# A change to a kernel

A Trainium2 kernel in raw Bass. Each change is traced through the code before it is run; then its result is given, and at the end why.

## The inputs

From the reference program:

~~~python
kernel_name = 'mk_flamingo_gated_d1_seqx_r8_32e749'
~~~

The reference program's inputs, by name, type and shape:

~~~text
x: float32 [16, 256, 128]
ctx_1024: float32 [16, 64, 128]
mask_1x1xSxS2_ik0: int32 [1, 1, 256, 64]
g_xattn: float32 [1]
g_ffn: float32 [1]
L0_xattn_wq: float32 [128, 128]
L0_xattn_bq: float32 [128]
L0_xattn_wk: float32 [128, 128]
L0_xattn_bk: float32 [128]
L0_xattn_wv: float32 [128, 128]
L0_xattn_bv: float32 [128]
L0_xattn_wo: float32 [128, 128]
L0_xattn_bo: float32 [128]
L0_ffn_router_w: float32 [128, 8]
L0_ffn_router_b: float32 [8]
L0_ffn_w1: float32 [8, 128, 1024]
L0_ffn_b1: float32 [8, 1024]
L0_ffn_w2: float32 [8, 512, 128]
L0_ffn_b2: float32 [8, 128]
~~~

## The kernel

This version passes the check below. Parts that the changes do not touch are left out, as marked.

~~~python
from contextlib import ExitStack
import concourse.bass as bass
from concourse import mybir
ALU = mybir.AluOpType
ACT = mybir.ActivationFunctionType
AX = mybir.AxisListType
F32 = mybir.dt.float32
F32R = mybir.dt.float32r
BF16 = mybir.dt.bfloat16
I32 = mybir.dt.int32
P = 128
MASKED = -(2.0 ** 100)
def need(eng, sem, value):
    if isinstance(value, int) and value <= 0:
        return
    eng.wait_ge(sem, value)
def gated_xattn_moe(nc, x, ctx_in, mask, g_xattn, g_ffn, wq, bq, wk, bk, wv, bv, wo, bo,
                    router_w, router_b, w1, b1, w2, b2, out):
    B, S, D = x.shape
    C = ctx_in.shape[1]
    H = 16
    DK = D // H
    E = router_w.shape[1]
    F2 = w1.shape[2]
    F = F2 // 2
    FB = F // P
    TB = S // P
    T = B * TB
    N = B * S
    G = 4
    HG = H // G
    SLOT = P // G
    H2 = H // 2
    PAIRS = H // 2
    SCALE = float(DK) ** -0.5
    EPS = 1e-5
    CH = 4
    CT = T // CH
    FP = B // 2
    ROW = 2 * D + 8
    REGION = N + P
    FT = T + E - 1
    SPARE = FT - T
    ROWS = E * REGION + SPARE * P
    NO_TOKEN = 2 * N
    GT = 4 * TB
    GROUPS = [(0, 3), (3, 6), (6, 9), (9, 11), (11, 13), (13, 16)]
    LAST_GROUP = len(GROUPS) - 1
    EARLY = 3
    ET = GROUPS[EARLY][1] * TB
    T1 = (ET * P - E * (P - 1)) // P
    T2 = FT - T1
    routed_by = {}
    for n, (b0, b1_) in enumerate(GROUPS):
        for b in range(b0, b1_):
            routed_by[b] = n
    LATE = B - 4
    logits_at = {b: b + (3 if b < LATE else 2) for b in range(B)}
    choose_at = [logits_at[b_end - 1] for b0, b_end in GROUPS]
    place_at = [n + 1 for n in choose_at]
    choose_at[LAST_GROUP] = place_at[LAST_GROUP] = B + 9
    routed = nc.dram_tensor("routed_rows", (ROWS, ROW), F32, kind="Internal").ap()
    pad_block = routed[E * REGION:E * REGION + P, :].rearrange("(a b) r -> a (b r)", a=16)
    out_rows = out.rearrange("b s d -> (b s) d")
    with ExitStack() as stack:
        def sb(name, shape, dt=F32):
            return stack.enter_context(nc.sbuf_tensor("sb_" + name, shape, dt))
        def sem(name):
            return stack.enter_context(nc.semaphore(name))
        ident = sb("ident", [P, P])
        identb = sb("identb", [P, P], BF16)
        before = sb("before", [P, P], BF16)
        ones_b = sb("ones_b", [P, P], BF16)
        head_of_row = sb("head_of_row", [P, H])
        head4 = sb("head4", [P, HG])
        head8 = sb("head8", [P, H2])
        of_slot = sb("of_slot", [P, SLOT])
        of_head = sb("of_head", [P, HG])
        shift_cols = sb("shift_cols", [P, 2, P], BF16)
        key_cols = sb("key_cols", [P, P], BF16)
        v_one = sb("v_one", [P, 2 * 32])
        rev_expert = sb("rev_expert", [P, E])
        rev_int = sb("rev_int", [P, E], I32)
        region0 = sb("region0", [P, E])
        region_int = sb("region_int", [P, E], I32)
        region_first = sb("region_first", [P, E])
        minus_half = sb("minus_half", [P, CT])
        pad_rows = sb("pad_rows", [P, ROW])
        w_q = sb("w_q", [P, D])
        w_k = sb("w_k", [P, D])
        w_v = sb("w_v", [P, D])
        w_vp = sb("w_vp", [P, D])
        w_o = sb("w_o", [P, D])
        w_r = sb("w_r", [P, E])
        b_q = sb("b_q", [P, 1])
        b_k = sb("b_k", [P, 1])
        b_v = sb("b_v", [P, 1])
        b_vb = sb("b_vb", [P, P])
        b_o = sb("b_o", [P, D])
        bo_g = sb("bo_g", [P, D])
        b_r = sb("b_r", [P, E])
        gates = sb("gates", [P, 2])
        tanh_g = sb("tanh_g", [P, 2])
        w_1 = sb("w_1", [P, E, F2])
        w_2 = sb("w_2", [P, E, FB, D])
        b2_g = sb("b2_g", [P, E, D])
        b1_in_rows = sb("b1_in_rows", [E * F2 // P, P])
        b1T = sb("b1T", [P, E, F2 // P])
        xr = sb("xr", [P, T, ROW])
        ctx_sb = sb("ctx_sb", [P, B // 2, D])
        early = sb("early", [P, 4096])
        k4 = sb("k4", [P, B, HG, C])
        k8 = sb("k8", [P, B, H2, C], BF16)
        v_st = sb("v_st", [P, B, G, 64])
        mask_i = sb("mask_i", [P, TB, C], I32)
        mask_b = sb("mask_b", [P, TB, 2, C], BF16)
        maskT = sb("maskT", [P, S], BF16)
        stats = sb("stats", [P, CT, 6])
        mv1 = sb("mv1", [P, T, 2])
        rstd1 = sb("rstd1", [P, T])
        nmr1 = sb("nmr1", [P, T])
        neg1 = sb("neg1", [P, CT])
        ve1 = sb("ve1", [P, CT])
        qT = sb("qT", [P, B, S])
        qm = sb("qm", [P, B, S], BF16)
# ... lines 126 to 153 left out
        NR = T1
# ... lines 155 to 179 left out
        def bank(name, n=1):
            return stack.enter_context(nc.psum_tensor("ps_" + name, [P, n * 512], F32))
# ... lines 182 to 213 left out
        route_dve, onehot_ready, rank_psum, rank_read, region_ready, pos_ready, scattered = (
            sem(n) for n in ("route_dve", "onehot_ready", "rank_psum", "rank_read", "region_ready", "pos_ready", "scattered"))
# ... lines 216 to 224 left out
        W_IN = 8 * 16
        W_PARTS = 4
        W_BIG = (2 * W_PARTS + 1) * 16
        IDENT = 2
        CONSTANTS = 14
        FIRST, LAST = -2, B + 3
        def up_bank(k):
            return (psA[:, 0:512], psB[3][:, :])[k]
        def gate_bank(k):
            return (psA[:, 512:1024], psB[2][:, :])[k]
        def turn2_bank(b):
            return psB[1] if b < B - 2 else psB[0]
        def rank_bank(n):
            return psB[2] if n < LAST_GROUP else psB[0]
        def has(b):
            return 0 <= b < B
        block = stack.enter_context(nc.Block())
        @block.sync
        def _(sp):
# ... lines 244 to 270 left out
            def fetch(u, k):
                need(sp, stored[k], 16 * u)
                r = sp.value_load(tile_row[0:1, bass.ds(NR * u + k, 1)], min_val=0, max_val=ROWS - P)
                sp.dma_start(fr[:, k, :], routed[bass.ds(r, P), :]).then_inc(row_in[k], 16)
            sp.wait_ge(shift_psum, B)
            sp.wait_ge(scattered1, 16 * ET)
            sp.wait_ge(table1_ready, 2)
            for t in range(T1):
# ... lines 279 to 281 left out
            for e in range(E):
                r = sp.value_load(pad_i[0:1, e:e + 1], min_val=0, max_val=ROWS - P)
                sp.dma_start(routed[bass.ds(r, P), :].rearrange("(a b) r -> a (b r)", a=16), pad_block).then_inc(padded, 16)
            sp.wait_ge(scattered, 16 * (T - ET))
            sp.wait_ge(padded, 16 * E)
            sp.wait_ge(table_ready, 2)
            for t in range(T1, FT):
                fetch(t // NR, t % NR)
        @block.gpsimd
        def _(pool):
            pool.memset(ident[:, :], 0.0).then_inc(const_pool, 1)
            pool.wait_ge(const_pool, 1)
            pool.affine_select(out=ident[:, :], in_=ident[:, :], compare_op=ALU.not_equal, fill=1.0,
                               base=0, pattern=[[-1, P]], channel_multiplier=1).then_inc(const_pool, 1)
            pool.memset(before[:, :], 1.0).then_inc(const_pool, 1)
            pool.memset(pad_rows[:, :], 0.0).then_inc(const_pool, 1)
            pool.wait_ge(const_pool, 4)
            pool.affine_select(out=before[:, :], in_=before[:, :], compare_op=ALU.is_gt, fill=0.0,
                               base=0, pattern=[[1, P]], channel_multiplier=-1).then_inc(const_pool, 1)
            pool.iota(pad_rows[:, 2 * D:2 * D + 1].bitcast(I32), [[0, 1]], base=NO_TOKEN,
                      channel_multiplier=1).then_inc(const_pool, 1)
            pool.memset(ones_b[:, :], 1.0).then_inc(const_pool, 1)
            pool.memset(zero_e[:, :], 0.0).then_inc(const_pool, 1)
            pool.memset(minus_half[:, :], -0.5).then_inc(const_pool, 1)
            pool.iota(rev_int[:, :], [[-1, E]], base=E, channel_multiplier=0).then_inc(const_pool, 1)
            pool.iota(region_int[:, :], [[REGION, E]], base=0, channel_multiplier=0).then_inc(const_pool, 1)
            pool.iota(tile_i[:, :, :], [[P, T2], [0, E]], base=0, channel_multiplier=0).then_inc(const_pool, 1)
            pool.memset(xr[:, :, 2 * D:], 0.0).then_inc(const_pool, 1)
            pool.wait_ge(const_pool, 13)
            pool.iota(xr[:, :, 2 * D:2 * D + 1].bitcast(I32), [[P, T], [0, 1]], base=0,
                      channel_multiplier=1).then_inc(const_pool, 1)
            def rstd(c):
                t0, t1 = c * CT, (c + 1) * CT
                pool.wait_ge(stats_done, 2 * CT * (c + 1))
                need(pool, rstd_ready, 2 * c)
                pool.tensor_scalar(neg1[:, :], mv1[:, t0:t1, 0], -1.0, None, ALU.mult).then_inc(rstd_step, 1)
                pool.tensor_scalar(ve1[:, :], mv1[:, t0:t1, 1], EPS, None, ALU.add).then_inc(rstd_step, 1)
                pool.wait_ge(rstd_step, 2 * c + 2)
                pool.tensor_tensor(rstd1[:, t0:t1], ve1[:, :], minus_half[:, :], ALU.pow).then_inc(rstd_ready, 1)
                pool.wait_ge(rstd_ready, 2 * c + 1)
                pool.tensor_tensor(nmr1[:, t0:t1], neg1[:, :], rstd1[:, t0:t1], ALU.mult).then_inc(rstd_ready, 1)
            for c in range(CH):
                rstd(c)
            def add_bias(b):
                pool.wait_ge(bo_ready, 1)
                need(pool, t_psum, b // 2 + 1)
                pool.tensor_tensor(xr[:, b * TB:(b + 1) * TB, 0:D], xr[:, b * TB:(b + 1) * TB, 0:D],
                                   bo_g[:, None, :].to_broadcast([P, TB, D]), ALU.add).then_inc(xb_ready, 1)
            def scatter(t):
                b = t // TB
                pool.wait_ge(pos_ready, routed_by[b] + 1)
                pool.wait_ge(h_ready, t + 1)
                pool.wait_ge(const_pool, CONSTANTS)
                pool.indirect_dma_start(
                    routed[:, :], bass.IndirectOffsetOnAxis(ap=pos[:, t:t + 1], axis=0),
                    xr[:, t, :], None, bounds_check=ROWS - 1, oob_is_err=True)\
                    .then_inc(scattered1 if t < ET else scattered, 16)
            def rstd_2(b):
                par = b % 2
                pool.wait_ge(mv2_ready, TB * (b + 1))
                need(pool, h_ready, TB * (b - 1))
                need(pool, rstd2_ready, 2 * b)
                pool.tensor_scalar(neg2[:, :], mv2[:, par, :, 0], -1.0, None, ALU.mult).then_inc(rstd2_step, 1)
                pool.tensor_scalar(ve2[:, :], mv2[:, par, :, 1], EPS, None, ALU.add).then_inc(rstd2_step, 1)
                pool.wait_ge(rstd2_step, 2 * b + 2)
                pool.tensor_tensor(rstd2[:, par, :], ve2[:, :], minus_half[:, 0:TB], ALU.pow).then_inc(rstd2_ready, 1)
                pool.wait_ge(rstd2_ready, 2 * b + 1)
                pool.tensor_tensor(nmr2[:, par, :], neg2[:, :], rstd2[:, par, :], ALU.mult).then_inc(rstd2_ready, 1)
            ready, sent, biased = 0, 0, 0
            while biased < 2:
                add_bias(biased)
                biased += 1
            for i in range(1, B):
                rstd_2(i - 1)
                for n, (b0, b_end) in enumerate(GROUPS):
                    if place_at[n] == i and n <= EARLY:
                        ready = b_end * TB
                room = 3
                while sent < ready and room:
                    scatter(sent)
                    sent += 1
                    room -= 1
                while biased < min(3 * i + 3, B):
                    add_bias(biased)
                    biased += 1
                if i == 6:
                    pool.wait_ge(w_big, W_BIG)
                    pool.wait_ge(tanh_done, 1)
                    pool.tensor_scalar(b2_g[:, :, :].rearrange("p e d -> p (e d)"),
                                       b2_g[:, :, :].rearrange("p e d -> p (e d)"), tanh_g[:, 1:2], None, ALU.mult)\
                        .then_inc(b2_ready, 1)
            while sent < ready:
                scatter(sent)
                sent += 1
            def residual(t):
                e = pool.value_load(tile_expert[0:1, t:t + 1], min_val=0, max_val=E - 1)
                k = t % NR
                pool.wait_ge(row_in[k], 16 * (t // NR + 1))
                pool.tensor_tensor(fr[:, k, 0:D], fr[:, k, 0:D],
                                   b2_g[:, bass.ds(e, 1), :].rearrange("p o d -> p (o d)"), ALU.add).then_inc(res_ready, 1)
            def store(t):
                u, k = t // NR, t % NR
                pool.wait_ge(fo_ready[k], u + 1)
                pool.indirect_dma_start(
                    out_rows, bass.IndirectOffsetOnAxis(ap=fr[:, k, 2 * D:2 * D + 1].bitcast(I32), axis=0),
                    fo[:, k, :], None, bounds_check=N - 1, oob_is_err=False).then_inc(stored[k], 16)
            pool.wait_ge(table1_ready, 2)
            pool.wait_ge(b2_ready, 1)
            residual(0)
            residual(1)
            scatter(ET)
            scatter(ET + 1)
            rstd_2(B - 1)
            for t in range(FT):
                if t + 2 == T1:
                    pool.wait_ge(table_ready, 2)
                if t + 2 < FT:
                    residual(t + 2)
                if t == 0:
                    scatter(ET + 2)
                    scatter(ET + 3)
                elif 6 <= t < 9:
                    scatter(ET + 4 + 2 * (t - 6))
                    scatter(ET + 5 + 2 * (t - 6))
                elif 9 <= t < 12:
                    store(2 * t - 13)
                    store(2 * t - 12)
                else:
                    store(t - 1)
            store(FT - 1)
            for k in range(NR):
                pool.wait_ge(stored[k], 16 * ((FT + NR - 1 - k) // NR))
        @block.scalar
        def _(act):
            act.dma_start(mask_i[:, :, :], mask.rearrange("a b (t p) c -> p (a b t) c", p=P)).then_inc(mask_sem, 16)
            act.dma_start(b_k[:, :], bk.rearrange("(d o) -> d o", o=1)).then_inc(wk_sem, 16)
            act.dma_start(w_q[:, :], wq).then_inc(wqk_sem, 16)
            act.dma_start(b_q[:, :], bq.rearrange("(d o) -> d o", o=1)).then_inc(wqk_sem, 16)
            def values_in(c):
                act.wait_ge(v_psum, c + 1)
                act.wait_ge(v_zero, 6)
                for half in range(2):
                    r0 = C * half
                    act.activation(v_st[r0:r0 + C, 4 * c:4 * c + 4, :, 16:48]
                                   .rearrange("p b g (k h d) -> p (b g) k h d", h=2, d=DK)[:, :, :, half, :],
                                   psB[c][r0:r0 + C, :].rearrange("p (n k h d) -> p n k h d", k=2, h=2, d=DK)
                                   [:, :, :, half, :], ACT.Copy).then_inc(v_ready, 1)
            def normalize(j):
                act.wait_ge(rstd_ready, 2 * (j // 2) + 2)
                need(act, t_psum, j - 1)
                for k in range(1, 4, 2):
                    t = 4 * j + k
                    act.activation(xh[:, j % 2, k, :], xr[:, t, 0:D], ACT.Identity, bias=nmr1[:, t:t + 1],
                                   scale=rstd1[:, t:t + 1]).then_inc(xh_act, 1)
            def turn_out(j):
                act.wait_ge(t_psum, j + 1)
                need(act, q_psum, j - 1)
                act.activation(turned[:, j % 2, :], (psO, psY)[j % 2][:, :], ACT.Copy).then_inc(t_evac, 1)
            def queries(j):
                act.wait_ge(q_psum, j + 1)
                act.activation(qT[:, 2 * j:2 * j + 2, :].rearrange("p b s -> p (b s)"),
                               psA[:, (j % 2) * 512:(j % 2 + 1) * 512], ACT.Identity, bias=b_q[:, 0:1]).then_inc(q_ready, 1)
            def keys8(h):
                act.wait_ge(k_evac, 1)
                act.wait_ge(const_dve, 4)
                act.activation(k8[:, :, h, :], kT[:, :, :], ACT.Copy, scale=head8[:, h:h + 1]).then_inc(k8_ready, 1)
            act.wait_ge(ctx_psum, 2)
            act.activation(ctxT[:, 8:16, :, :],
                           psY[:, :].rearrange("p (b c) -> p b c", b=8)[:, :, None, :].to_broadcast([P, 8, 2, C]), ACT.Copy).then_inc(ctx_evac1, 1)
            act.wait_ge(wk_sem, 32)
            act.wait_ge(k_psum, 1)
            act.activation(kT[:, :, :].rearrange("p b c -> p (b c)"), psA[:, :], ACT.Identity, bias=b_k[:, 0:1])\
                .then_inc(k_evac, 1)
            act.wait_ge(wqk_sem, 32)
            keys8(0)
            normalize(0)
            normalize(1)
            for j in range(FP):
                turn_out(j)
                if j >= 1:
                    queries(j - 1)
                if j + 2 < FP:
                    normalize(j + 2)
                if j < 3:
                    keys8(j + 1)
                if j >= 2 and j < 6:
                    values_in(j - 2)
                if j == 4:
                    act.wait_ge(w_in, W_IN)
                    act.activation(tanh_g[:, :], gates[:, :], ACT.Tanh).then_inc(tanh_done, 1)
            queries(FP - 1)
            def exps(i):
                need(act, pv_done, i)
                for g in range(G):
                    act.wait_ge(b_psum, G * i + g + 1)
                    act.activation(pT[:, g, :, :].rearrange("p a s -> p (a s)"), psB[g][:, :], ACT.Exp, scale=SCALE)\
                        .then_inc(p_ready, 1)
            def norm2(b):
                par = b % 2
                act.wait_ge(rstd2_ready, 2 * b + 2)
                for k in range(TB):
                    t = TB * b + k
                    act.activation(xr[:, t, D:2 * D], xr[:, t, 0:D], ACT.Identity, bias=nmr2[:, par, k:k + 1],
                                   scale=rstd2[:, par, k:k + 1]).then_inc(h_ready, 1)
            def logits_out(b):
                act.wait_ge(lg_psum, b + 1)
                act.activation(lg_raw[:, TB * b:TB * (b + 1), :].rearrange("p t e -> p (t e)"), psB[0][:, 0:TB * E], ACT.Copy)\
                    .then_inc(lg_ready, 1)
            def turn2_out(b):
                act.wait_ge(t2_psum, b + 1)
                need(act, lg_psum, b - 1)
                act.activation(h2T[:, b % 2, :], turn2_bank(b)[:, 0:S], ACT.Copy).then_inc(t2_evac, 1)
            def shifts(b):
                act.wait_ge(shift_psum, b + 1)
                need(act, b_psum, G * (b - 1))
                act.activation(sm[:, b % 2, :], psY16[:, 0:S], ACT.Copy).then_inc(sm_ready, 1)
            for i in range(FIRST, B - 1):
                if has(i):
                    exps(i)
                if has(i - 3) and logits_at[i - 3] == i:
                    logits_out(i - 3)
                if has(i - 2):
                    turn2_out(i - 2)
                if has(i - 2) and logits_at[i - 2] == i:
                    logits_out(i - 2)
                if has(i - 1):
                    norm2(i - 1)
                if has(i + 1):
                    shifts(i + 1)
            def weights(t):
                k = t % 2
                e = act.value_load(tile_expert[0:1, t:t + 1], min_val=0, max_val=E - 1)
                need(act, a_psum2, t - 1)
                act.activation(w_1s[:, k, 0:F], w_1[:, bass.ds(e, 1), 0:F].rearrange("p o f -> p (o f)"), ACT.Copy)\
                    .then_inc(w1_act, 1)
            def rows(t):
                k = t % 2
                act.wait_ge(fx_psum, t + 1)
                need(act, a_psum2, t - 1)
                act.activation(fxT[:, k, :], psB[1][:, 0:P], ACT.Copy).then_inc(fx_ready, 1)
            def gates_of(t):
                k = t % 2
                e = act.value_load(tile_expert[0:1, t:t + 1], min_val=0, max_val=E - 1)
                act.wait_ge(g_psum, t + 1)
                for f in range(FB):
                    act.activation(sig[:, k, f * P:(f + 1) * P], gate_bank(k)[:, f * P:(f + 1) * P], ACT.Sigmoid,
                                   bias=b1T[:, bass.ds(e, 1), FB + f:FB + f + 1].rearrange("p o f -> p (o f)"))\
                        .then_inc(sig_ready, 1)
# ... lines 530 to 562 left out
        def _(dve):
# ... lines 564 to 594 left out
            def statistics(c):
                dve.wait_ge(x_in[c], 16)
                need(dve, stats_done, 2 * CT * c)
                for k in range(CT):
                    dve.bn_stats(stats[:, k, :], xr[:, c * CT + k, 0:D]).then_inc(stats_done, 1)
                dve.wait_ge(stats_done, 2 * CT * c + CT)
                for k in range(CT):
                    dve.bn_aggr(mv1[:, c * CT + k, :], stats[:, k, :]).then_inc(stats_done, 1)
            def queries(j):
                dve.wait_ge(q_ready, j + 1)
                dve.tensor_copy(qm[:, 2 * j:2 * j + 2, :], qT[:, 2 * j:2 * j + 2, :]).then_inc(qm_ready, 1)
            def normalize(j):
                dve.wait_ge(rstd_ready, 2 * (j // 2) + 1)
                need(dve, t_psum, j - 1)
                for k in range(0, 4, 2):
                    t = 4 * j + k
                    dve.tensor_scalar(xh[:, j % 2, k, :], xr[:, t, 0:D], mv1[:, t, 0:1], rstd1[:, t:t + 1],
                                      ALU.subtract, ALU.mult).then_inc(xh_dve, 1)
            def keys4(h):
                dve.tensor_scalar(k4[:, :, h, :], kT[:, :, :], head4[:, h:h + 1], None, ALU.mult).then_inc(k4_ready, 1)
            def keys8(h):
                dve.tensor_scalar(k8[:, :, h, :], kT[:, :, :], head8[:, h:h + 1], None, ALU.mult).then_inc(k8_ready, 1)
# ... lines 617 to 666 left out
            dve.wait_ge(const_dve, 12)
            def invert(b):
                dve.wait_ge(pv_done, b + 1)
                need(dve, o_ready, b)
                dve.reciprocal(inv[:, :], psO[:, S:2 * S]).then_inc(inv_ready, 1)
                dve.wait_ge(inv_ready, b + 1)
                need(dve, wo_psum, b)
                dve.tensor_tensor(oT[:, :], psO[:, 0:S], inv[:, :], ALU.mult).then_inc(o_ready, 1)
            def maximum(b, t):
                dve.wait_ge(a_psum, TB * b + t + 1)
                dve.tensor_reduce(top[:, b % 2, t, :], psA[:, :].rearrange("p (h k) -> p h k", k=C), AX.X,
                                  ALU.max).then_inc(a_max, 1)
            def add_residual(b):
                dve.wait_ge(wo_psum, b + 1)
                dve.wait_ge(xb_ready, b + 1)
                dve.scalar_tensor_tensor(out=xr[:, TB * b:TB * (b + 1), 0:D],
                                         in0=psY[:, 0:S].rearrange("p (t d) -> p t d", d=D),
                                         scalar=tanh_g[:, 0:1], in1=xr[:, TB * b:TB * (b + 1), 0:D],
                                         op0=ALU.mult, op1=ALU.add).then_inc(x2_ready, 1)
            def statistics2(b):
                dve.wait_ge(x2_ready, b + 1)
                for k in range(TB):
                    dve.bn_stats(st2[:, k, :], xr[:, TB * b + k, 0:D]).then_inc(st2_done, 1)
            def moments2(b):
                dve.wait_ge(st2_done, TB * (b + 1))
                need(dve, rstd2_ready, 2 * (b - 1))
                for k in range(TB):
                    dve.bn_aggr(mv2[:, b % 2, k, :], st2[:, k, :]).then_inc(mv2_ready, 1)
            def shift_high(b):
                dve.wait_ge(a_max, TB * (b + 1))
                need(dve, shift_psum, b)
                if b == 0:
                    dve.wait_ge(shift_zero, 1)
                dve.tensor_scalar(shift_parts[:, :, :, 0:HG], tops[:, b % 2, :, :, :], -1.0, None, ALU.mult)\
                    .then_inc(shift_hi, 1)
            def shift_low(b):
                dve.wait_ge(shift_hi, b + 1)
                dve.scalar_tensor_tensor(out=shift_parts[:, :, :, HG:2 * HG], in0=tops[:, b % 2, :, :, :], scalar=-1.0,
                                         in1=shift_parts[:, :, :, 0:HG], op0=ALU.mult, op1=ALU.subtract)\
                    .then_inc(shift_ready, 1)
            def choose(n):
                b0, b_end = GROUPS[n]
                t0, t1 = b0 * TB, b_end * TB
                nt = t1 - t0
                r = 7 * n
                dve.wait_ge(lg_ready, b_end)
                dve.tensor_tensor(lg[:, 0:nt, :], lg_raw[:, t0:t1, :], b_r[:, None, :].to_broadcast([P, nt, E]), ALU.add)\
                    .then_inc(route_dve, 1)
                dve.wait_ge(route_dve, r + 1)
                dve.tensor_reduce(lmax[:, 0:nt], lg[:, 0:nt, :], AX.X, ALU.max).then_inc(route_dve, 1)
                dve.wait_ge(route_dve, r + 2)
                dve.tensor_tensor(leq[:, 0:nt, :], lg[:, 0:nt, :], lmax[:, 0:nt, None].to_broadcast([P, nt, E]),
                                  ALU.is_equal).then_inc(route_dve, 1)
                dve.wait_ge(route_dve, r + 3)
                dve.tensor_tensor(lrev[:, 0:nt, :], leq[:, 0:nt, :], rev_expert[:, None, :].to_broadcast([P, nt, E]),
                                  ALU.mult).then_inc(route_dve, 1)
                dve.wait_ge(route_dve, r + 4)
                dve.tensor_reduce(lbest[:, 0:nt], lrev[:, 0:nt, :], AX.X, ALU.max).then_inc(route_dve, 1)
                dve.wait_ge(route_dve, r + 5)
                dve.tensor_tensor(onehot[:, t0:t1, :], lrev[:, 0:nt, :], lbest[:, 0:nt, None].to_broadcast([P, nt, E]),
                                  ALU.is_equal).then_inc(onehot_ready, 1)
            def place(n):
                b0, b_end = GROUPS[n]
                t0, t1 = b0 * TB, b_end * TB
                nt = t1 - t0
                r = 7 * n
                dve.wait_ge(rank_psum, n + 1)
                need(dve, region_ready, n)
                dve.tensor_tensor(slot[:, 0:nt, :], rank_bank(n)[:, 0:nt * E].rearrange("p (t e) -> p t e", e=E),
                                  region0[:, None, :].to_broadcast([P, nt, E]), ALU.add).then_inc(route_dve, 1)
                dve.wait_ge(route_dve, r + 6)
                dve.tensor_tensor(region0[:, :], rank_bank(n)[:, nt * E:(nt + 1) * E], region0[:, :], ALU.add)\
                    .then_inc(region_ready, 1)
                dve.tensor_tensor(slot1[:, 0:nt, :], slot[:, 0:nt, :], onehot[:, t0:t1, :], ALU.mult).then_inc(route_dve, 1)
                dve.wait_ge(route_dve, r + 7)
                with nc.allow_low_precision(reason="row numbers: integers below 2**24"):
                    dve.tensor_reduce(pos[:, t0:t1], slot1[:, 0:nt, :], AX.X, ALU.add).then_inc(pos_ready, 1)
            for i in range(FIRST, B - 1):
                if has(i - 1):
                    invert(i - 1)
                if has(i + 1):
                    maximum(i + 1, 0)
                if has(i - 1):
                    add_residual(i - 1)
                    statistics2(i - 1)
                    moments2(i - 1)
                for n, (b0, b_end) in enumerate(GROUPS):
                    if place_at[n] == i:
                        place(n)
                if has(i + 1):
                    maximum(i + 1, 1)
                if has(i + 1):
                    shift_high(i + 1)
                    shift_low(i + 1)
                for n, (b0, b_end) in enumerate(GROUPS):
                    if choose_at[n] == i:
                        choose(n)
            chain = [0]
            def link(ins):
                chain[0] += 1
                ins.then_inc(table_dve, 1)
                dve.wait_ge(table_dve, chain[0])
            def first_table():
                link(dve.tensor_tensor(count_i, region0[0:1, :], region_first[0:1, :], ALU.subtract))
                link(dve.tensor_scalar(count_i, count_i, -P, None, ALU.bitwise_and))
                link(dve.tensor_copy(full, count_i))
                link(dve.tensor_tensor_scan(cum, full, zero_e[:, :], 0.0, ALU.add, ALU.add))
                link(dve.tensor_scalar(jump, full, -1.0, float(REGION), ALU.mult, ALU.add))
                link(dve.tensor_tensor(past[:, 0:T1, :], tile_0[:, 0:T1, :], cum[:, None, :].to_broadcast([1, T1, E]), ALU.is_ge))
                link(dve.tensor_tensor(jumps[:, 0:T1, :], past[:, 0:T1, :], jump[:, None, :].to_broadcast([1, T1, E]), ALU.mult))
                with nc.allow_low_precision(reason="expert numbers: integers below 8"):
                    dve.tensor_reduce(tile_expert[:, 0:T1], past[:, 0:T1, :], AX.X, ALU.add).then_inc(table1_ready, 1)
                link(dve.tensor_reduce(r_sum[:, 0:T1], jumps[:, 0:T1, :], AX.X, ALU.add))
                dve.tensor_tensor(tile_row[:, 0:T1], tile_0[:, 0:T1, 0], r_sum[:, 0:T1], ALU.add).then_inc(table1_ready, 1)
            def tiles_taken():
                link(dve.tensor_tensor(part, full, cum, ALU.subtract))
                link(dve.tensor_scalar(part, part, float(T1 * P), 0.0, ALU.add, ALU.max))
                dve.memset(taken[:, E:E + 1], 0.0).then_inc(table_dve, 1)
                chain[0] += 1
                link(dve.tensor_tensor(taken[:, 0:E], part, full, ALU.min))
                link(dve.tensor_tensor(step_e, taken[:, 1:E + 1], taken[:, 0:E], ALU.subtract))
                link(dve.tensor_scalar(step_e, step_e, float(REGION), None, ALU.add))
            def tiles_left():
                link(dve.scalar_tensor_tensor(out=count_i, in0=region0[0:1, :], scalar=float(P - 1), in1=region_first[0:1, :],
                                              op0=ALU.add, op1=ALU.subtract))
                link(dve.tensor_scalar(count_i, count_i, -P, None, ALU.bitwise_and))
                link(dve.tensor_tensor(full, count_i, taken[:, 0:E], ALU.subtract))
                link(dve.tensor_tensor_scan(cum2, full, zero_e[:, :], 0.0, ALU.add, ALU.add))
                link(dve.tensor_tensor(jump2, step_e, full, ALU.subtract))
            def second_table():
                link(dve.tensor_tensor(past[:, :, :], tile_0[:, :, :], cum2[:, None, :].to_broadcast([1, T2, E]), ALU.is_ge))
                link(dve.tensor_tensor(jumps[:, :, :], past[:, :, :], jump2[:, None, :].to_broadcast([1, T2, E]), ALU.mult))
                link(dve.tensor_reduce(e_sum, past[:, :, :], AX.X, ALU.add))
            def second_rows():
                link(dve.tensor_reduce(r_sum, jumps[:, :, :], AX.X, ALU.add))
                dve.tensor_scalar(tile_expert[:, T1:FT], e_sum, float(E - 1), None, ALU.min).then_inc(table_ready, 1)
                dve.scalar_tensor_tensor(out=tile_row[:, T1:FT], in0=r_sum, scalar=taken[:, 0:1], in1=tile_0[:, :, 0],
                                         op0=ALU.add, op1=ALU.add).then_inc(table_ready, 1)
            def weights(t):
                k = t % 2
                f0 = F if t < T1 else 0
                e = dve.value_load(tile_expert[0:1, t:t + 1], min_val=0, max_val=E - 1)
                need(dve, a_psum2, t - 1)
                dve.tensor_copy(w_1s[:, k, f0:], w_1[:, bass.ds(e, 1), f0:].rearrange("p o f -> p (o f)"))\
                    .then_inc(w1_ready, 1)
            def gate(t):
                k = t % 2
                e = dve.value_load(tile_expert[0:1, t:t + 1], min_val=0, max_val=E - 1)
                dve.wait_ge(a_psum2, t + 1)
                need(dve, y_psum, t - 1)
                for f in range(FB):
                    dve.wait_ge(sig_ready, FB * t + f + 1)
                    dve.scalar_tensor_tensor(
                        out=hid[:, k, f * P:(f + 1) * P], in0=up_bank(k)[:, f * P:(f + 1) * P],
                        scalar=b1T[:, bass.ds(e, 1), f:f + 1].rearrange("p o f -> p (o f)"),
                        in1=sig[:, k, f * P:(f + 1) * P], op0=ALU.add, op1=ALU.mult).then_inc(hid_ready, 1)
            def finish(t):
                k = t % NR
                dve.wait_ge(y_psum, t + 1)
                dve.wait_ge(res_ready, t + 1)
                need(dve, stored[k], 16 * (t // NR))
                dve.scalar_tensor_tensor(out=fo[:, k, :], in0=(psO, psY)[t % 2][:, 0:D], scalar=tanh_g[:, 1:2],
                                         in1=fr[:, k, 0:D], op0=ALU.mult, op1=ALU.add).then_inc(fo_ready[k], 1)
            invert(B - 2)
            first_table()
            dve.wait_ge(table1_ready, 2)
            dve.wait_ge(w_big, W_BIG)
            weights(0)
            weights(1)
            add_residual(B - 2)
            statistics2(B - 2)
            moments2(B - 2)
            place(LAST_GROUP - 1)
            invert(B - 1)
            gate(0)
            for t in range(FT):
                if t == 0:
                    add_residual(B - 1)
                    statistics2(B - 1)
                    moments2(B - 1)
                if t + 2 < FT:
                    weights(t + 2)
                if t + 1 < FT:
                    gate(t + 1)
                finish(t)
                if t == 2:
                    tiles_taken()
                if t == 4:
                    choose(LAST_GROUP)
                if t == 5:
                    place(LAST_GROUP)
                    dve.wait_ge(region_ready, LAST_GROUP + 1)
                    dve.tensor_copy(pad_i[:, :], region0[0:1, :]).then_inc(pad_ready, 1)
                if t == 6:
                    tiles_left()
                if t == 7:
                    second_table()
                if t == 8:
                    second_rows()
                    dve.wait_ge(table_ready, 2)
        @block.tensor
        def _(pe):
            pe.wait_ge(const_pool, IDENT)
            pe.wait_ge(ctx_sem, 16)
            for c in range(2):
                for k in range(4):
                    last = pe.transpose((psO, psY)[c][:, k * P:(k + 1) * P], ctx_sb[:, 4 * c + k, :], ident[:, :])
                last.then_inc(ctx_psum, 1)
            pe.wait_ge(wk_sem, 32)
            for c in range(2):
                pe.wait_ge((ctx_evac, ctx_evac1)[c], 1)
                last = pe.matmul(psA[:, c * 512:(c + 1) * 512], w_k[:, :], ctxT[:, 8 * c:8 * c + 8, 0, :],
                                 start=True, stop=True)
            last.then_inc(k_psum, 1)
            pe.wait_ge(mask_dve, 1)
            pe.wait_ge(const_dve, 1)
            for t in range(TB):
                last = pe.transpose(psO16[:, t * P:(t + 1) * P], mask_b[:, t, :, :].rearrange("p a k -> p (a k)"),
                                    identb[:, :])
            last.then_inc(mask_psum, 1)
            def turn_in(j):
                if j == 0:
                    pe.wait_ge(mask_evac, 1)
                need(pe, t_evac, j - 1)
                pe.wait_ge(xh_dve, 2 * (j + 1))
                pe.wait_ge(xh_act, 2 * (j + 1))
                for k in range(4):
                    last = pe.transpose((psO, psY)[j % 2][:, k * P:(k + 1) * P], xh[:, j % 2, k, :], ident[:, :])
                last.then_inc(t_psum, 1)
            def project(j):
                pe.wait_ge(t_evac, j + 1)
                need(pe, q_ready, j - 1)
                pe.matmul(psA[:, (j % 2) * 512:(j % 2 + 1) * 512], w_q[:, :], turned[:, j % 2, :], start=True, stop=True)\
                    .then_inc(q_psum, 1)
            def project_values(c):
                if c == 0:
                    pe.wait_ge(wv_swapped, 2)
                for k in range(4):
                    last = pe.matmul(psB[c][:, k * D:(k + 1) * D], ctxT[:, 4 * c + k, :, :].rearrange("p r c -> p (r c)"),
                                     w_vp[:, :], start=True, stop=True)
                last.then_inc(v_psum, 1)
            pe.wait_ge(wqk_sem, 32)
            pe.wait_ge(k_evac, 1)
            for j in range(FP):
                turn_in(j)
                if j >= 1:
                    project(j - 1)
                if 1 <= j < 5:
                    project_values(j - 1)
                if j == FP - 1:
                    pe.wait_ge(w_in, W_IN)
                    pe.wait_ge(v_ready, 2)
                    pe.wait_ge(bv_ready, 1)
                    pe.transpose(psB[0][:, 0:E * F2 // P], b1_in_rows[:, :], ident[0:E * F2 // P, 0:E * F2 // P])
                    pe.matmul(psB[0][:, P:2 * P], b_vb[:, :], w_o[:, :], start=True, stop=True).then_inc(bo_psum, 1)
            project(FP - 1)
            def maxima(b, t):
                need(pe, a_max, TB * b + t)
                pe.wait_ge(qm_ready, b // 2 + 1)
                for hf in range(2):
                    r = slice(C * hf, C * hf + C)
                    pe.matmul(psA[:, hf * 512:(hf + 1) * 512], qm[r, b, t * P:(t + 1) * P],
                              k8[r, b, :, :].rearrange("p h k -> p (h k)"), start=True, stop=False,
                              tile_position=(C * hf, 0))
                for hf in range(2):
                    r = slice(C * hf, C * hf + C)
                    last = pe.matmul(psA[:, hf * 512:(hf + 1) * 512], maskT[r, t * P:(t + 1) * P],
                                     identb[r, None, C * hf:C * hf + C].to_broadcast([C, H2, C]), start=False, stop=True,
                                     tile_position=(C * hf, 0))
                last.then_inc(a_psum, 1)
            def scores(b):
                need(pe, p_ready, G * b)
                need(pe, lg_ready, sum(at < b for at in logits_at.values()))
                need(pe, t2_evac, b - 2)
                need(pe, region_ready, sum(at < b for at in place_at))
                if b == 0:
                    pe.wait_ge(bo_sum, 1)
# ... lines 944 to 951 left out
            def masks(b):
                for k in range(2):
                    for g in range(G):
                        r = slice(C * (g % 2), C * (g % 2) + C)
                        pe.matmul(psB[g][:, k * S:(k + 1) * S], key_cols[r, :], maskT[r, :], start=False, stop=False,
                                  tile_position=(C * (g % 2), 0), skip_group_check=True)
            def subtract_maxima(b):
                pe.wait_ge(sm_ready, b + 1)
                for k in range(2):
                    for g in range(G):
                        r = slice(SLOT * g, SLOT * g + SLOT)
                        last = pe.matmul(psB[g][:, k * S:(k + 1) * S], shift_cols[r, k, :], sm[r, b % 2, :], start=False,
                                         stop=(k == 1), tile_position=(SLOT * g, 0), skip_group_check=True)
                        if k == 1:
                            last.then_inc(b_psum, 1)
            def values(b, c):
                pe.wait_ge(p_ready, G * (b + 1))
                need(pe, o_ready, b)
                for k in range(2):
                    for g in range(G):
                        c0 = 32 - 32 * k
                        kept = (v_st[:, b, g, c0:c0 + 32], v_one[:, c0:c0 + 32])[c]
                        last = pe.matmul(psO[SLOT * g:SLOT * g + SLOT, c * S:(c + 1) * S], kept, pT[:, g, k, :],
                                         start=(k == 0), stop=(k == 1), tile_position=(0, SLOT * g))
                return last
            def output(b):
                pe.wait_ge(o_ready, b + 1)
                need(pe, sm_ready, min(b + 2, B))
                if b == B - 1:
                    pe.wait_ge(x2_ready, b)
                for t in range(TB):
                    last = pe.matmul(psY[:, t * D:(t + 1) * D], oT[:, t * P:(t + 1) * P], w_o[:, :], start=True, stop=True)
                last.then_inc(wo_psum, 1)
            def turn2(b):
                pe.wait_ge(h_ready, TB * (b + 1))
                need(pe, p_ready, min(G * (b + 2) + 2, G * B))
                if b >= B - 2:
                    pe.wait_ge(lg_ready, b)
                for k in range(TB):
                    last = pe.transpose(turn2_bank(b)[:, k * P:(k + 1) * P], xr[:, TB * b + k, D:2 * D], ident[:, :])
                last.then_inc(t2_psum, 1)
            def logits(b):
                pe.wait_ge(t2_evac, b + 1)
                need(pe, p_ready, min(G * logits_at[b] + 1, G * B))
                need(pe, lg_ready, b)
                for k in range(TB):
                    last = pe.matmul(psB[0][:, k * E:(k + 1) * E], h2T[:, b % 2, k * P:(k + 1) * P], w_r[:, :],
                                     start=True, stop=True)
                last.then_inc(lg_psum, 1)
            def ranks(n):
                b0, b_end = GROUPS[n]
                t0, t1 = b0 * TB, b_end * TB
                nt = t1 - t0
                pe.wait_ge(onehot_ready, n + 1)
                need(pe, region_ready, n)
                need(pe, p_ready, min(G * place_at[n] + 3, G * B))
                if n == LAST_GROUP:
                    pe.wait_ge(lg_ready, B)
                pe.matmul(rank_bank(n)[:, 0:nt * E], before[:, :], onehot[:, t0:t1, :], start=True, stop=False,
# ... lines 1011 to 1017 left out
            def shifts(b):
                pe.wait_ge(shift_ready, b + 1)
                need(pe, x2_ready, b - 1)
                for t in range(TB):
                    last = pe.transpose(psY16[:, t * P:(t + 1) * P], shift[:, t, :], identb[:, :])
                last.then_inc(shift_psum, 1)
# ... lines 1024 to 1029 left out
            pe.wait_ge(t_evac, FP)
            for i in range(FIRST, B):
                if has(i):
                    subtract_maxima(i)
                if has(i - 1):
                    output(i - 1)
                if has(i - 3) and logits_at[i - 3] == i:
                    logits(i - 3)
                if has(i - 2):
                    turn2(i - 2)
                if has(i + 1):
                    maxima(i + 1, 1)
                for n, (b0, b_end) in enumerate(GROUPS):
                    if place_at[n] == i:
                        ranks(n)
                if has(i):
                    values(i, 1)
                    values(i, 0).then_inc(pv_done, 1)
                if has(i - 2) and logits_at[i - 2] == i:
                    logits(i - 2)
                if has(i + 1):
                    scores(i + 1)
                    masks(i + 1)
                    shifts(i + 1)
                if has(i + 2):
                    maxima(i + 2, 0)
            pe.wait_ge(table1_ready, 2)
            pe.wait_ge(w_big, W_BIG)
            def turn(t):
                j = t % NR
                pe.wait_ge(row_in[j], 16 * (t // NR + 1))
                need(pe, fx_ready, t)
                if t == 0:
                    pe.wait_ge(t2_evac, B - 2)
                pe.transpose(psB[1][:, 0:P], fr[:, j, D:2 * D], ident[:, :]).then_inc(fx_psum, 1)
            def up(t):
# ... lines 1066 to 1072 left out
                if t == 1:
                    pe.wait_ge(region_ready, LAST_GROUP)
                for c, done in ((1, g_psum), (0, a_psum2)):
                    for f in range(FB):
# ... lines 1077 to 1096 left out
            for t in range(FT):
# ... lines 1098 to 1111 left out
                if t == 5:
                    ranks(LAST_GROUP)
                if t == T1:
                    pe.wait_ge(table_ready, 2)
                down(t)
_INS = ['x', 'ctx_1024', 'mask_1x1xSxS2_ik0', 'g_xattn', 'g_ffn', 'L0_xattn_wq', 'L0_xattn_bq', 'L0_xattn_wk',
        'L0_xattn_bk', 'L0_xattn_wv', 'L0_xattn_bv', 'L0_xattn_wo', 'L0_xattn_bo', 'L0_ffn_router_w',
        'L0_ffn_router_b', 'L0_ffn_w1', 'L0_ffn_b1', 'L0_ffn_w2', 'L0_ffn_b2']
def kernel(**inputs):
# ... lines 1121 to 1126 left out
    for name in _INS:
        a = _np.ascontiguousarray(inputs[name])
        arrays[f"in_{name}_dram"] = a
        args.append(nc.dram_tensor(f"in_{name}_dram", a.shape, _mybir.dt.from_np(a.dtype), kind="ExternalInput").ap())
    shape = inputs['x'].shape
    out = nc.dram_tensor("out_0_dram", shape, _mybir.dt.float32, kind="ExternalOutput").ap()
# ... lines 1133 to 1136 left out
~~~

## The check

Each version is built for the chip and then run in the instruction-level simulator with its race detector on. The run must end, and the outputs must be finite and agree with the reference within bounds. A version can fail by a data race, a semaphore race, a deadlock, NaN or inf, wrong values, a read of memory that it has not written, or a refusal by the build. The simulator fills memory that was never written with NaN and refuses most reads of bytes that still belong to an earlier tile.

## Change 1, to the kernel above

~~~diff
--- before.py
+++ after.py
@@ -46,10 +46,11 @@
     GT = 4 * TB
     GROUPS = [(0, 3), (3, 6), (6, 9), (9, 11), (11, 13), (13, 16)]
     LAST_GROUP = len(GROUPS) - 1
-    EARLY = 3
+    EARLY = 2
     ET = GROUPS[EARLY][1] * TB
     T1 = (ET * P - E * (P - 1)) // P
     T2 = FT - T1
+    LT = GROUPS[LAST_GROUP - 2][1] * TB
     routed_by = {}
     for n, (b0, b1_) in enumerate(GROUPS):
         for b in range(b0, b1_):
@@ -354,7 +355,7 @@
             for i in range(1, B):
                 rstd_2(i - 1)
                 for n, (b0, b_end) in enumerate(GROUPS):
-                    if place_at[n] == i and n <= EARLY:
+                    if place_at[n] == i and n < LAST_GROUP - 1:
                         ready = b_end * TB
                 room = 3
                 while sent < ready and room:
@@ -389,8 +390,8 @@
             pool.wait_ge(b2_ready, 1)
             residual(0)
             residual(1)
-            scatter(ET)
-            scatter(ET + 1)
+            scatter(LT)
+            scatter(LT + 1)
             rstd_2(B - 1)
             for t in range(FT):
                 if t + 2 == T1:
@@ -398,14 +399,15 @@
                 if t + 2 < FT:
                     residual(t + 2)
                 if t == 0:
-                    scatter(ET + 2)
-                    scatter(ET + 3)
-                elif 6 <= t < 9:
-                    scatter(ET + 4 + 2 * (t - 6))
-                    scatter(ET + 5 + 2 * (t - 6))
-                elif 9 <= t < 12:
-                    store(2 * t - 13)
-                    store(2 * t - 12)
+                    scatter(LT + 2)
+                    scatter(LT + 3)
+                elif 6 <= t < 8:
+                    scatter(LT + 4 + 3 * (t - 6))
+                    scatter(LT + 5 + 3 * (t - 6))
+                    scatter(LT + 6 + 3 * (t - 6))
+                elif 8 <= t < 10:
+                    store(2 * t - 11)
+                    store(2 * t - 10)
                 else:
                     store(t - 1)
             store(FT - 1)
@@ -741,26 +743,6 @@
                 dve.wait_ge(route_dve, r + 7)
                 with nc.allow_low_precision(reason="row numbers: integers below 2**24"):
                     dve.tensor_reduce(pos[:, t0:t1], slot1[:, 0:nt, :], AX.X, ALU.add).then_inc(pos_ready, 1)
-            for i in range(FIRST, B - 1):
-                if has(i - 1):
-                    invert(i - 1)
-                if has(i + 1):
-                    maximum(i + 1, 0)
-                if has(i - 1):
-                    add_residual(i - 1)
-                    statistics2(i - 1)
-                    moments2(i - 1)
-                for n, (b0, b_end) in enumerate(GROUPS):
-                    if place_at[n] == i:
-                        place(n)
-                if has(i + 1):
-                    maximum(i + 1, 1)
-                if has(i + 1):
-                    shift_high(i + 1)
-                    shift_low(i + 1)
-                for n, (b0, b_end) in enumerate(GROUPS):
-                    if choose_at[n] == i:
-                        choose(n)
             chain = [0]
             def link(ins):
                 chain[0] += 1
@@ -802,6 +784,28 @@
                 dve.tensor_scalar(tile_expert[:, T1:FT], e_sum, float(E - 1), None, ALU.min).then_inc(table_ready, 1)
                 dve.scalar_tensor_tensor(out=tile_row[:, T1:FT], in0=r_sum, scalar=taken[:, 0:1], in1=tile_0[:, :, 0],
                                          op0=ALU.add, op1=ALU.add).then_inc(table_ready, 1)
+            for i in range(FIRST, B - 1):
+                if has(i - 1):
+                    invert(i - 1)
+                if has(i + 1):
+                    maximum(i + 1, 0)
+                if has(i - 1):
+                    add_residual(i - 1)
+                    statistics2(i - 1)
+                    moments2(i - 1)
+                for n, (b0, b_end) in enumerate(GROUPS):
+                    if place_at[n] == i:
+                        place(n)
+                if has(i + 1):
+                    maximum(i + 1, 1)
+                if has(i + 1):
+                    shift_high(i + 1)
+                    shift_low(i + 1)
+                for n, (b0, b_end) in enumerate(GROUPS):
+                    if choose_at[n] == i:
+                        choose(n)
+                if i == place_at[EARLY] + 1:
+                    first_table()
             def weights(t):
                 k = t % 2
                 f0 = F if t < T1 else 0
@@ -828,7 +832,6 @@
                 dve.scalar_tensor_tensor(out=fo[:, k, :], in0=(psO, psY)[t % 2][:, 0:D], scalar=tanh_g[:, 1:2],
                                          in1=fr[:, k, 0:D], op0=ALU.mult, op1=ALU.add).then_inc(fo_ready[k], 1)
             invert(B - 2)
-            first_table()
             dve.wait_ge(table1_ready, 2)
             dve.wait_ge(w_big, W_BIG)
             weights(0)
@@ -859,9 +862,8 @@
                     dve.tensor_copy(pad_i[:, :], region0[0:1, :]).then_inc(pad_ready, 1)
                 if t == 6:
                     tiles_left()
+                    second_table()
                 if t == 7:
-                    second_table()
-                if t == 8:
                     second_rows()
                     dve.wait_ge(table_ready, 2)
         @block.tensor
~~~

### Trace

1. The hunks, in order.
- Constants: `EARLY` 3→2; `ET`, `T1`, `T2` and `NR = T1` follow; new `LT`. This resizes the `fr`, `fo` and `row_in`/`stored`/`fo_ready` slots, and the table arrays of length `T2`.
- Pool loop: the `ready` condition becomes `n < LAST_GROUP - 1`.
- Pool tail: `scatter(ET…)` becomes `scatter(LT…)`; scatters and stores are repacked over t = 6..9.
- DVE: the main attention loop moves below the table helper definitions and gains `if i == place_at[EARLY] + 1: first_table()`; the later `first_table()` call goes.
- DVE tail: `second_table` moves to t = 6, `second_rows` to t = 7.

2. Numbers. The groups end at 16, so B = 16. `normalize(j)` handles four tiles and waits for chunk j//2, so CT = 8, T = 32, TB = 2. E is taken as 8 ("integers below 8"). Old scatters run to 22+9 = 31, which fits T = 32.
Old: ET = 22, T1 = (2816−1016)//128 = 14, T2 = 25.
New: ET = 18, T1 = (2304−1016)//128 = 10, FT = 39, T2 = 29, NR = 10, LT = GROUPS[3][1]*2 = 22. The slice `0:T1` fits in T2.

3. Are all tiles scattered exactly once? `n < 4` admits groups 0..3, as `n <= 3` did, so `ready` ends at 22 and the loops send 0..21. Then come 22, 23; at t = 0, 24, 25; at t = 6, 26..28; at t = 7, 29..31. That is 32 in all. `scattered1 if t < ET` gets 18 increments of 16, and SP waits for `16 * ET`; `scattered` gets 14, and SP waits for `16 * (T - ET)` = 16*14. Tiles 18..21 change semaphore and both totals match.

4. Are all stores issued once? t = 1..5 give 0..4; t = 8 gives `2*8-11` = 5 and 6; t = 9 gives 7 and 8; t = 10 goes to `store(t - 1)` = 9; the end is `store(38)`. No gap. The final wait for slot k, (39+9−k)//10, is 4 for k = 0..8 and 3 for k = 9, which are the counts of t ≡ k mod 10 below 39.

5. When does `first_table` run, and what does `region0` hold? `logits_at` is b+3 below 12, else b+2. Last members 2, 5, 8, 10, 12 give `choose_at` 5, 8, 11, 13, 14 and `place_at` 6, 9, 12, 14, 15. The call is at i = 13, after place(2) at 12 and before place(3) at 14. So `region0` counts groups 0..2, i.e. 18 tiles, which matches ET = 18. The call stands inside the range −2..14, so it runs exactly once.

6. Is the `region0` read ordered after its write? place(2) writes `region0`, then `slot1`, then executes `dve.wait_ge(route_dve, r + 7)` on the later `slot1` instruction. The Trainium skill's PSUM page calls the VectorE queue strict FIFO. Its Vector page warns that a same-engine read-after-write needs a semaphore or an intervening op; here the wait is on a later op, and a whole iteration of VectorE work follows. At the other end, `link` waits for the first read, so place(3) cannot overwrite `region0` too soon.

7. Does the move disturb counts? choose(3) at i = 13 takes `route_dve` to 26; `first_table` uses only `table_dve` and `table1_ready`; place(3) then takes 27 and 28. `chain` still runs first_table, tiles_taken, tiles_left, second_table, second_rows. `full` and `cum` must survive place(3), choose(4) and place(4) until t = 2; those printed functions write `lg`, `slot` and similar names. Their storage lines are left out, so an alias cannot be examined.

8. Can the earlier table release a fetch into `fr` too soon? `table1_ready` no longer implies the end of the VectorE loop. SP also has `sp.wait_ge(shift_psum, B)`. PE makes the 16th increment in shifts(15) at i = 14, after values(14), scores(15), masks(15) and maxima(15,1); and shifts(15) waits `shift_ready` 16, so VectorE is past shift_low(15). The old call also followed invert(14), whose `pv_done` wait was 15; values(14) precedes that transpose on PE. Only choose(4) and invert(14) are newly unordered on VectorE, and neither names `fr`.

9. Are the first ten fetched tiles fully written? Counts are rounded down by `bitwise_and -P`, so only full tiles of the first 18 source tiles are taken; at least 1288 rows give ten. `scattered1` covers them. Scatters 18..31 land past the counted rows of each expert, hence outside those ten tiles. The pads start at the final count, farther on.

10. Does the second table cover the rest? `tiles_taken` uses `float(T1 * P)` = 1280, so the taken rows sum to 1280. `tile_row[:, T1:FT]` has 29 entries, as do `r_sum`, `e_sum` and `tile_0`. At least 22 tiles remain, so at most seven are spare, matching SPARE = 7 in ROWS.

11. Ordering at t = 6 and 7. t = 5 ends with `dve.wait_ge(region_ready, LAST_GROUP + 1)`, then `tiles_left`; each link waits, so `cum2` and `jump2` exist before `second_table`. `e_sum` is linked before `second_rows`. weights(10) at t = 8 reads `tile_expert[10]` after the t = 7 wait on `table_ready`. With the old t = 8 placement weights(10) would have read it first, so this move is needed.

12. Deadlock round the slots? Pool at t = 6 waits `pos_ready` 6, made on VectorE at t = 5; finish(5) needs residual(5), issued at pool t = 3. Pool at t = 8 waits `table_ready`, made after finish(7); residual(7) was at t = 5. residual(10) then needs fetch(1,0): all scatters were issued by t = 7, pads follow `region0` at t = 5, and `stored[0]` comes from store(0) at t = 1. residual(12) at t = 10 needs store(2), done at t = 3. Later, residual(t+2) needs store(t−8), long issued. No cycle.

13. Other engines. PE has `if t == T1: pe.wait_ge(table_ready, 2)` before down(10). VectorE's `f0` switches at T1. The ScalarE tail and part of the PE tail are left out; a fixed 14 there cannot be ruled out. Space: `fr` loses 4*ROW*4 = 4224 bytes and `fo` 2048, against about 128 bytes per table array.

14. Forecast: no printed line yields a fault. The riskiest new access is the earlier fetch into `fr`, closed by `sp.wait_ge(shift_psum, B)`; next is weights(10) on `tile_expert`, closed by the t = 7 wait. Hidden aliases remain the residual risk. A pass is forecast.

Verdict before the run: it passes the check (chance of passing: 82 in 100).

### Result

The version passed the check. It also gave the right result on a Trainium2 chip.

## Why change 1 passed

A near version failed with a data race:

~~~text
RaceCondition: Single-core race (core 0)
READ(routed_rows) without proper synchronization with prior op WRITE(routed_rows) that updates scattered to 16, but this READ only waited on scattered >= 0. Both are SDMA packets (numbered per (queue, engine) ring, over the whole run, in the order their producers registered them): prior is packet #18 on SWDGE queue 0 (qPoolDynamic) engine 0; current is packets on HWDGE queue of SP (qSPDynamicHW) engines 0,1,2,3,4,5,6,7,8,9,10,11,12,13,14,15 (#32 on engine 0): different DMA queues, and nothing but a waited semaphore orders packets across queues. Remedy: wait the earlier DMA's semaphore before i [cut]
[cut]
~~~

From that version to this one (the hunks that bear on the fault; 2 others are left out):

~~~diff
--- before.py
+++ after.py
@@ -743,24 +744,4 @@
                 with nc.allow_low_precision(reason="row numbers: integers below 2**24"):
                     dve.tensor_reduce(pos[:, t0:t1], slot1[:, 0:nt, :], AX.X, ALU.add).then_inc(pos_ready, 1)
-            for i in range(FIRST, B - 1):
-                if has(i - 1):
-                    invert(i - 1)
-                if has(i + 1):
-                    maximum(i + 1, 0)
-                if has(i - 1):
-                    add_residual(i - 1)
-                    statistics2(i - 1)
-                    moments2(i - 1)
-                for n, (b0, b_end) in enumerate(GROUPS):
-                    if place_at[n] == i:
-                        place(n)
-                if has(i + 1):
-                    maximum(i + 1, 1)
-                if has(i + 1):
-                    shift_high(i + 1)
-                    shift_low(i + 1)
-                for n, (b0, b_end) in enumerate(GROUPS):
-                    if choose_at[n] == i:
-                        choose(n)
             chain = [0]
             def link(ins):
@@ -804,4 +785,26 @@
                 dve.scalar_tensor_tensor(out=tile_row[:, T1:FT], in0=r_sum, scalar=taken[:, 0:1], in1=tile_0[:, :, 0],
                                          op0=ALU.add, op1=ALU.add).then_inc(table_ready, 1)
+            for i in range(FIRST, B - 1):
+                if has(i - 1):
+                    invert(i - 1)
+                if has(i + 1):
+                    maximum(i + 1, 0)
+                if has(i - 1):
+                    add_residual(i - 1)
+                    statistics2(i - 1)
+                    moments2(i - 1)
+                for n, (b0, b_end) in enumerate(GROUPS):
+                    if place_at[n] == i:
+                        place(n)
+                if has(i + 1):
+                    maximum(i + 1, 1)
+                if has(i + 1):
+                    shift_high(i + 1)
+                    shift_low(i + 1)
+                for n, (b0, b_end) in enumerate(GROUPS):
+                    if choose_at[n] == i:
+                        choose(n)
+                if i == place_at[EARLY] + 1:
+                    first_table()
             def weights(t):
                 k = t % 2
@@ -830,5 +833,4 @@
                                          in1=fr[:, k, 0:D], op0=ALU.mult, op1=ALU.add).then_inc(fo_ready[k], 1)
             invert(B - 2)
-            first_table()
             dve.wait_ge(table1_ready, 2)
             dve.wait_ge(w_big, W_BIG)
~~~

The easiest place to break is the match between the rows `first_table` counts and the scatters SP awaits before its first fetches. With `EARLY = 2`, ET is 18, and the only scatter wait printed in SP before those fetches is `sp.wait_ge(scattered1, 16 * ET)`. Tiles 18 to 21 now increment `scattered`, which SP awaits only after the first T1 fetches.

The passing version calls `first_table()` under `if i == place_at[EARLY] + 1:`, at i = 13. `place(2)` ran at 12 and `place(3)` runs at 14, so `region0` then counts exactly the 18 tiles behind `scattered1`.

The near version called `first_table()` after the loop and `invert(B - 2)`. By then `place(3)` had added group 3, so the table counted 22 tiles and could send an early fetch to rows that tiles 18 to 21 write. The message fits: the unordered write "updates scattered to 16", the value made by the first scatter on that semaphore, tile 18, and the SP read "only waited on scattered >= 0". The fetch at fault is likely one of the first T1, as the message names no tile.

The original kernel was safe with the late call because `EARLY = 3` made ET 22. The deciding rule comes from code and message: a waited semaphore must cover every scatter whose rows the table admits. The skill's DMA page agrees that only a completion semaphore orders DMAs.

The trace in hindsight. The forecast was right. Steps 5 and 9 decided it: `region0` holds groups 0..2 at i = 13, 18 tiles, and later scatters land beyond the counted rows. Recounts agree: T1 = 10, T2 = 29, LT = 22, 18 and 14 scatters, final store counts 4 and 3. Step 14 ranked the early `fr` fetch as riskiest; the near run instead points to the pairing of table and `ET` that step 5 had already closed. Steps 7 and 13 rested partly on left-out lines (storage of `full` and `cum`, engine tails, `fr` and `fo` shapes); the pass shows no fault there in the simulated run, and the chip run gave the right result.

To carry over. When a change shrinks the set of scatters that an early wait covers, check that the row table built for the early fetches is taken from the running counts at that same cut, before the next group is added.
